# A change to a kernel

A Trainium2 kernel in raw Bass. Each change is traced through the code before it is run; then its result is given, and at the end why.

## The inputs

From the reference program:

~~~python
kernel_name = 'mk_vit_tower_postln_d1_tok_img768_r4_9e1d5a'
~~~

The reference program's inputs, by name, type and shape:

~~~text
x: float32 [16, 3, 64, 64]
L0_tok_W0: float32 [64, 48]
L0_tok_b0: float32 [64]
L0_tok_W1: float32 [64, 192]
L0_tok_b1: float32 [64]
L0_tok_W2: float32 [64, 768]
L0_tok_b2: float32 [64]
L0_tok_Wf: float32 [192, 192]
L0_tok_bf: float32 [192]
L0_tok_idx0: int32 [4096]
L0_tok_idx1: int32 [1024]
L0_tok_idx2: int32 [256]
L0_attn_Wq: float32 [192, 192]
L0_attn_Wk: float32 [192, 192]
L0_attn_Wv: float32 [192, 192]
L0_attn_Wo: float32 [192, 192]
L0_attn_Wg: float32 [192, 192]
L0_attn_lr_weight: float32 [12, 1, 192]
L0_attn_lr_bias: float32 [12, 1]
L0_attn_learnable_token_idx: float32 [16]
L0_attn_norm_weight: float32 [12, 16]
L0_attn_norm_bias: float32 [12, 16]
L0_attn_post_norm_weight: float32 [192]
L0_attn_post_norm_bias: float32 [192]
L0_attn_W1: float32 [12, 16, 64]
L0_attn_b1: float32 [12, 1, 64]
L0_attn_W2: float32 [12, 64, 16]
L0_attn_b2: float32 [12, 1, 16]
L0_ffn_w1: float32 [192, 96]
L0_ffn_b1: float32 [96]
L0_ffn_w2: float32 [96, 8]
L0_ffn_b2: float32 [8]
L0_ffn_down_w: float32 [8, 192, 256]
L0_ffn_down_b: float32 [8, 256]
L0_ffn_up_w: float32 [8, 256, 192]
L0_ffn_gamma: float32 [192]
L0_ffn_beta: float32 [192]
~~~

## The kernel

This version passes the check below. Parts that the changes do not touch are left out, as marked.

~~~python
import numpy as np
import concourse.bass as bass
from concourse import mybir
from contextlib import ExitStack
F32 = mybir.dt.float32
U32 = mybir.dt.uint32
ALU = mybir.AluOpType
ACT = mybir.ActivationFunctionType
AX = mybir.AxisListType.X
P = 128
B, T, W = 16, 256, 192
NH, D, F = 12, 16, 64
MB = 16
NS = T // MB
BH = P // MB
NU = NS * B // BH
WB = W - P
GP, CH, EMB = 16, 3, 64
SIDES = (64, 32, 16)
DIN = tuple(CH * (64 // s) ** 2 for s in SIDES)
# ... lines 21 to 23 left out
BANK = 512
NBANK = 8
EPS_INNER, EPS_LN, EPS_GATE = 1e-6, 1e-5, 1e-8
GELU_C, GELU_A, GELU_D = 0.79788456, 0.044715, 0.1070322243
def bcast(ap, axis, n):
    ap = ap.unsqueeze(axis)
    shape = list(ap.shape)
    shape[axis] = n
    return ap.broadcast_to(shape)
# ... lines 33 to 35 left out
    V = nc.vector
# ... lines 37 to 49 left out
def rsqrt_steps(tag):
    return [f"{tag}eps"] + inverse_root_steps(tag)
# ... lines 52 to 64 left out
def tokenizer(nc, A, hT, LR, ident):
# ... lines 66 to 79 left out
    with ExitStack() as ctx:
        sb = lambda name, shape, dt=F32: ctx.enter_context(nc.sbuf_tensor(name, shape, dt))
        sem = lambda name: ctx.enter_context(nc.semaphore(name))
# ... lines 83 to 86 left out
        G1 = sb("G1", [T1, GP * B * DIN[1]])
# ... lines 88 to 91 left out
        X2T = sb("X2T", [K2, GP // 2, B * T2])
# ... lines 93 to 118 left out
        with nc.Block() as block:
            @block.sync
            def _(sp):
                sp.dma_start(idx1[:], A["idx1"].bitcast(U32)).then_inc(idx_loaded, 16)
                sp.dma_start(idx2[:], A["idx2"].bitcast(U32)).then_inc(idx_loaded, 16)
                sp.dma_start(idx0[:].rearrange("p (t g) -> p t g", t=2),
                             A["idx0"].bitcast(U32).rearrange("(t p) g -> p t g", t=2)).then_inc(idx_loaded, 16)
                loads = [
# ... lines 127 to 134 left out
                for dst, src in loads:
                    sp.dma_start(dst, src).then_inc(weights_loaded, 16)
# ... lines 137 to 167 left out
            def _(pe):
# ... lines 169 to 219 left out
                def rates(i):
# ... lines 221 to 224 left out
                    nc.tensor.matmul(pb[0:NH, :], lrB[:], HB[:, i % 2, :], start=False, stop=True).then_inc(filled, 1)
# ... lines 226 to 238 left out
            def _(act):
                def job(k, out, in_, func=ACT.Copy, **kw):
                    act.wait_ge(filled, k + 1)
                    nc.scalar.activation(out, in_, func, **kw).then_inc(act_emptied, 1)
# ... lines 243 to 262 left out
            def _(dve):
# ... lines 264 to 299 left out
                dve.wait_ge(filled, J_LR + 1)
                nc.vector.tensor_scalar(LR[:], bank[J_LR % NBANK][:, 0:NU * NH], float(D), float(D),
                                        ALU.mult, ALU.add).then_inc(lr_steps, 1)
                dve.wait_ge(lr_steps, 1)
# ... lines 304 to 312 stand in the diff
PADDED = SLOTS + [None] * (-NJ % 4)
NP = len(PADDED)
# ... lines 315 to 326 stand in the diff
    if engine == "act":
        return ACT_STEPS.index(job) + 1
    return DVE_STEPS.index(DVE_OF.get(job, job)) + 1
def scan(nc, A, hT, attn, q_dram, LR, ident):
    with ExitStack() as ctx:
        sb = lambda name, shape: ctx.enter_context(nc.sbuf_tensor(name, shape, F32))
        two = lambda name, shape: [sb(f"{name}_{i}", shape) for i in range(2)]
        sem = lambda name: ctx.enter_context(nc.semaphore(name))
        HD, HF, HP = NH * D, NH * F, NH * P
        block_mask = sb("block_mask", [P, P])
# ... lines 337 to 349 stand in the diff
        hA, hB = two("hA", [P, P]), two("hB", [WB, P])
        QKV = sb("QKV", [P, 3 * W])
        K_bd, Q_bd = two("K_bd", [P, HP]), sb("Q_bd", [P, HP])
        KT, QT = sb("KT", [P, HP]), two("QT", [P, HP])
        M1T, M2T = two("M1T", [P, HP]), sb("M2T", [P, HP])
# ... lines 355 to 368 stand in the diff
        pe_filled, act_done, dve_done, pool_done = sem("pe_filled"), sem("act_done"), sem("dve_done"), sem("pool_done")
        h_loaded = [sem("h_loaded0"), sem("h_loaded1")]
        out_stored = [sem("out_stored0"), sem("out_stored1")]
        q_stored, first_projected, first_copied = sem("q_stored"), sem("first_projected"), sem("first_copied")
        done = {"act": act_done, "dve": dve_done}
# ... lines 374 to 381 left out
        def bank_of(s, job):
            return bank[(s.c * NP + SLOT_OF[job]) % NBANK]
        def act_at(s, name, back=0):
            return s.at(per["act"], ACT_STEPS.index(name) + 1, back)
        def dve_at(s, name, back=0):
            return s.at(per["dve"], DVE_STEPS.index(name) + 1, back)
        def pool_at(s, name, back=0):
            return s.at(per["pool"], POOL_STEPS.index(name) + 1, back)
        def pe_at(s, job, back=0):
            return s.at(NJ, SLOTS.index(job) + 1, back)
# ... lines 392 to 397 left out
        head = lambda ap, h, n: ap[:, h * n:(h + 1) * n]
        SPLIT = [(0, 2, 4, 6), (1, 3, 5, 7), (8, 10), (9, 11)]
        PLACE = {h: n for n, h in enumerate(h for hs in SPLIT for h in hs)}
        rows_of = lambda h: slice(F * (h % 2), F * (h % 2) + F)
        heads4 = lambda ap: ap.rearrange("p (h n) -> p h n", n=P)
        def split_view(ap, k):
            part = ap[:, 0:8 * P] if k < 2 else ap[:, 8 * P:]
            return part.rearrange("p (h two n) -> p two h n", two=2, n=P)[:, k % 2]
        def split_bank(pb, k):
            return pb[:, 0:len(SPLIT[k]) * P].rearrange("p (h n) -> p h n", n=P)
        def split_mask(m, k):
            return bcast(m[:, :], 1, len(SPLIT[k]))
        with nc.Block() as block:
            @block.sync
            def _(sp):
                w2v = A["W2"].rearrange("(q two) f d -> two f q d", two=2)
# ... lines 414 to 420 stand in the diff
                for k in range(2):
# ... lines 422 to 428 stand in the diff
                    sp.dma_start(hA[par][:], hT[row, 0:P, :].rearrange("u f k -> (u f) k")).then_inc(h_loaded[par], 16)
                    sp.dma_start(hB[par][:], hT[row, P:W, :].rearrange("u f k -> (u f) k")).then_inc(h_loaded[par], 16)
                def store_q(row):
                    sp.dma_start(q_dram[row, :, :].rearrange("u p k -> (u p) k"), QKV[:, 0:W]).then_inc(q_stored, 16)
                def first(s):
# ... lines 434 to 439 left out
                    sp.wait_ge(first_copied, 3)
                    store_q(slice(0, 1))
                    sp.wait_ge(act_done, act_at(s, "proj1"))
                    store_q(slice(1, 2))
                def body(s):
                    sp.wait_ge(pe_filled, pe_at(s, "proj1", 1))
                    load_h(bass.ds(s.i * 2 + (s.c + 2), 1), s.n)
                    sp.wait_ge(act_done, act_at(s, "proj1"))
# ... lines 448 to 451 left out
                def last(s):
                    sp.wait_ge(pool_done, pool_at(s, "out"))
                    sp.dma_start(attn[NU, :, :], out[s.p][:]).then_inc(out_stored[s.p], 16)
# ... lines 455 to 461 left out
            def _(pe):
                def free(s, job):
                    step, slot = PREV[SLOT_OF[job]]
                    prev = PADDED[slot]
                    r = READER[prev]
                    if not (isinstance(s.i, int) and s.c + step < 0):
                        pe.wait_ge(done[r], s.at(per[r], count_of(r, prev), -step))
                    return bank_of(s, job)
# ... lines 470 to 473 left out
                def proj(s):
                    pe.wait_ge(h_loaded[1 - s.n], s.i * 32 + 32 * ((s.c + 1) // 2 + 1))
                    for k in range(2):
                        projection(free(s, f"proj{k}"), k, 1 - s.n).then_inc(pe_filled, 1)
                def transposes(s, job, k, src, blocks):
                    pb = free(s, f"{job}{k}")
                    for m, h in enumerate(blocks):
                        q = nc.tensor.transpose(head(pb, m, P), head(src, h, P), ident[:])
                    q.then_inc(pe_filled, 1)
# ... lines 483 to 489 left out
                def w2T(s):
                    transposes(s, "w2T", 0, W2s[s.p], range(4))
                    transposes(s, "w2T", 1, W2s[s.p], range(4, 6))
                def m1(s):
                    pe.wait_ge(act_done, act_at(s, "kqT5"))
                    for k in range(3):
                        pb = free(s, f"m1{k}")
                        for m in range(4):
                            h = 4 * k + m
                            q = nc.tensor.matmul(head(pb, m, P), head(KT, h, P), head(QT[s.n], h, P), start=True, stop=True)
                        q.then_inc(pe_filled, 1)
# ... lines 501 to 520 stand in the diff
                        for m, h in enumerate(SPLIT[k]):
# ... lines 522 to 528 stand in the diff
                    pe.wait_ge(dve_done, dve_at(s, "attn3"))
                    def product(o, h):
                        nc.tensor.matmul(o, head(XbT[rows_of(h)], h // 2, P), head(W2s[s.p][rows_of(h)], h // 2, P),
                                         start=True, stop=False)
                        return nc.tensor.matmul(o, head(M2T, PLACE[h], P), head(G2bd[s.p], h, P), start=False, stop=True)
                    split_jobs(s, "z2b", product)
                def w2(s):
                    for k, qs in enumerate((range(4), range(4, 6))):
# ... lines 537 to 542 left out
                        if k == 1:
                            q = nc.tensor.matmul(pb[:, 2 * P:2 * P + HD], neg_last[:], G2[s.p][:], start=True, stop=True)
                        q.then_inc(pe_filled, 1)
                def skip(s, a, b=None):
# ... lines 547 to 602 stand in the diff
                pe.wait_ge(first_copied, 3)
                steps(pe, first, body, last)
            @block.scalar
            def _(act):
                def skip(s, a, b=None):
                    act.wait_ge(act_done, s.at(per["act"], ACT_STEPS.index(a)))
                    act.sem_inc(act_done, (ACT_STEPS.index(b) if b else len(ACT_STEPS)) - ACT_STEPS.index(a))
                def evac(s, job, dst, width=BANK, **kw):
                    act.wait_ge(pe_filled, pe_at(s, job))
                    nc.scalar.activation(dst, bank_of(s, job)[:, 0:width], ACT.Copy, **kw).then_inc(act_done, 1)
                def proj(s):
                    act.wait_ge(pool_done, pool_at(s, "t2"))
                    act.wait_ge(q_stored, s.at(16, 16))
                    for k in range(2):
                        evac(s, f"proj{k}", QKV[:, k * 288:(k + 1) * 288], 288)
                def kq(s):
                    for k in range(3):
                        evac(s, f"kqT{k}", KT[:, k * BANK:(k + 1) * BANK])
                    for k in range(3):
                        evac(s, f"kqT{3 + k}", QT[s.n][:, k * BANK:(k + 1) * BANK])
# ... lines 623 to 632 stand in the diff
                    if not (isinstance(s.i, int) and s.c == 1):
                        act.wait_ge(pool_done, pool_at(s, "zb_fold", 1))
                    for k in range(4):
                        act.wait_ge(pe_filled, pe_at(s, f"z2b{k}"))
                        nc.scalar.activation(split_view(Zb[:], k), split_bank(bank_of(s, f"z2b{k}"), k),
# ... lines 638 to 666 stand in the diff
                steps(act, first, body, last)
            @block.gpsimd
            def _(pool):
                TT = nc.gpsimd.tensor_tensor
                def skip(s, a, b=None):
                    pool.wait_ge(pool_done, s.at(per["pool"], POOL_STEPS.index(a)))
                    pool.sem_inc(pool_done, (POOL_STEPS.index(b) if b else len(POOL_STEPS)) - POOL_STEPS.index(a))
                def step(ins):
                    ins.then_inc(pool_done, 1)
# ... lines 676 to 688 left out
                def output(s):
                    pool.wait_ge(act_done, act_at(s, "z2b3"))
# ... lines 691 to 704 left out
                def first(s):
                    pool.wait_ge(first_copied, 3)
                    inputs(s)
                    skip(s, "b2_copy")
                def body(s):
                    pool.wait_ge(act_done, act_at(s, "proj1", 1))
                    pool.wait_ge(pe_filled, pe_at(s, "w11", 1))
                    inputs(s)
                    step(nc.gpsimd.tensor_copy(b2_copy[:], b2s[s.p][:]))
                    pool.wait_ge(out_stored[s.p], s.i * 16 + 16)
                    output(s)
                def last(s):
                    skip(s, "k_bd", "b2_copy")
# ... lines 718 to 724 stand in the diff
                def skip(s, a, b=None):
                    dve.wait_ge(dve_done, s.at(per["dve"], DVE_STEPS.index(a)))
                    dve.sem_inc(dve_done, (DVE_STEPS.index(b) if b else len(DVE_STEPS)) - DVE_STEPS.index(a))
                def own(s, name):
                    dve.wait_ge(dve_done, dve_at(s, name))
                def step(ins):
                    ins.then_inc(dve_done, 1)
                V = nc.vector
                by_head = lambda ap: ap.rearrange("p (h d) -> p h d", h=NH)
                stat = lambda k: bcast(st[:, k, :], 2, D)
                def halves(s, job, emit):
# ... lines 736 to 785 stand in the diff
                    step(V.scalar_tensor_tensor(by_head(zc[:]), stat(0), -1.0 / D, by_head(z[:]), ALU.mult, ALU.add))
                    own(s, "center")
                    step(V.tensor_tensor(zs[:], zc[:], zc[:], ALU.mult))
                    own(s, "square")
# ... lines 790 to 802 left out
                    own(s, "gx_xh")
                    step(V.tensor_reduce(st[:, 4, :], by_head(zs[:]), AX, ALU.add))
                    unit = s.i * (2 * NH) + (s.c - 1) * NH
# ... lines 806 to 812 stand in the diff
                    step(V.tensor_tensor(by_head(zc[:]), by_head(xh[:]), stat(4), ALU.mult))
                    step(V.scalar_tensor_tensor(by_head(g[:]), stat(3), -1.0 / D, by_head(g[:]), ALU.mult, ALU.add))
                    own(s, "sub1")
                    step(V.scalar_tensor_tensor(g[:], zc[:], -1.0 / D, g[:], ALU.mult, ALU.add))
                    own(s, "sub2")
                    step(V.tensor_tensor(by_head(G2[s.u][:]), by_head(g[:]), stat(5), ALU.mult))
                    own(s, "g2")
                    step(V.tensor_tensor(G2bd[s.u][:].rearrange("p (h b d) -> p h b d", h=NH, b=BH),
# ... lines 821 to 846 stand in the diff
                    made[0] += 1
                    if wait:
                        dve.wait_ge(consts_made, made[0])
                make(V.tensor_tensor(tok[:], tok[:], recip[:], ALU.add))
                make(V.tensor_scalar(tok[:], tok[:], 0.0, None, ALU.max))
# ... lines 852 to 867 stand in the diff
SIDE_PE = ["gate0", "gate1", "h2T0", "h2T1", "hidden", "oT0", "oT1", "logits", "h0", "h1"]
SIDE_ACT = ["square", "gate0", "gate1", "h2T0", "h2T1", "hidden", "oT0", "oT1", "exp"]
SIDE_POOL = ["query_beta", "gate_weight", "gate_bias", "xhat", "scale", "attention"]
# ... lines 871 to 873 left out
SIDE_DVE = (["i_mean", "i_center"] + [f"o_bn{j}" for j in range(GU)] + [f"h_bn{j}" for j in range(GU)] + ["i_var"]
# ... lines 875 to 888 left out
class Group:
    def __init__(self, i, c):
        self.i, self.c, self.par = i, c, c % 2
    def before(self, d):
        return Group(self.i, self.c - d)
    def loads(self, each):
# ... lines 895 to 911 left out
def layer_norm(nc, step, own, src, dst, stats, mv, rs, eps, tag):
    V = nc.vector
# ... lines 914 to 916 left out
    mean2, diff, m2, var = (mv[:, k, :] for k in range(4))
# ... lines 918 to 931 left out
def outputs(nc, A, hT, attn, q_dram, out_dram, ident):
    with ExitStack() as ctx:
        sb = lambda name, shape: ctx.enter_context(nc.sbuf_tensor(name, shape, F32))
        two = lambda name, shape: [sb(f"{name}_{i}", shape) for i in range(2)]
        sem = lambda name: ctx.enter_context(nc.semaphore(name))
        HR, GH, NS_ = W // 2, GU * NH, 2 * GU
# ... lines 938 to 947 left out
        sq, head_sum = sb("sq3", [P, GU, W]), sb("head_sum", [P, 2, GH])
# ... lines 949 to 952 left out
        var, rstd, root_tmp = sb("var", [P, GH + NS_]), sb("rstd", [P, GH + NS_]), sb("root_tmp", [P, GH + NS_])
# ... lines 954 to 972 left out
        pe_filled, act_done, dve_done, final_done = sem("m_pe_filled"), sem("m_act_done"), sem("m_dve_done"), sem("final_done")
        unit_pair = lambda pb: pb[:, 0:2 * W].rearrange("p (j n) -> p j n", j=2)
        heads = lambda t: t[:].rearrange("p u k -> p (u k)").rearrange("p (g d) -> p g d", d=D)
        def skipper(eng, counter, names):
            def skip(s, a, b):
                n = (names.index(b) if b else len(names)) - names.index(a)
                eng.wait_ge(counter, s.at(names, a) - 1)
                eng.sem_inc(counter, n)
            return skip
        with nc.Block() as block:
            @block.sync
            def _(sp):
                def load_rows(s):
                    for dst, src in ((O[s.par], attn[s.row(1, 1), :, :].rearrange("u p k -> p u k")),
                                     (Qr[s.par], q_dram[s.row(1), :, :].rearrange("u p k -> p u k"))):
                        sp.dma_start(dst[:], src).then_inc(rows_loaded[s.par], 16)
                def load_hT(s):
                    for dst, src in ((hA[s.par], hT[s.row(1), 0:P, :].rearrange("u f k -> f u k")),
                                     (hB[s.par], hT[s.row(1), P:W, :].rearrange("u f k -> f u k"))):
                        sp.dma_start(dst[:], src).then_inc(hT_loaded[s.par], 16)
# ... lines 993 to 996 left out
                for dst, src in ((WgA, A["Wg"][0:P, :]), (WgB, A["Wg"][P:W, :]), (WoA, A["Wo"][0:P, :]),
# ... lines 998 to 1000 left out
                    sp.dma_start(dst[:], src).then_inc(weights_loaded, 16)
                load_rows(Group(0, 1))
                load_hT(Group(0, 1))
                for dst, src in ((w1A[:], A["fw1"][0:P, :]), (w1B[0:WB, :], A["fw1"][P:W, :]), (w1B[WB:WB + 1, :], A["fb1"]),
                                 (w2r[0:HR, :], A["fw2"]), (w2r[HR:HR + 1, :], A["fb2"]),
                                 (rank[:], A["rank"].broadcast_to([P, E]))):
                    sp.dma_start(dst, src).then_inc(router_loaded, 16)
                dn = A["down"].rearrange("e h d -> h e d")
                for dst, src in ((downA[:].rearrange("p (e d) -> p e d", e=E), dn[0:P]),
# ... lines 1010 to 1013 left out
                    sp.dma_start(dst, src).then_inc(experts_loaded, 16)
# ... lines 1015 to 1029 left out
            def _(pe):
                skip = skipper(pe, side_pe, SIDE_PE)
                pe.sem_inc(side_pe, len(SIDE_PE))
                pe.sem_inc(pe_filled, len(MPE))
                pe.wait_ge(weights_loaded, 16 * 8)
                def transposes(src, names):
                    for name, (f0, f1) in zip(names, ((0, P), (P, W))):
                        for j in range(GU):
                            q = nc.tensor.transpose(turn[name][0:f1 - f0, j * P:(j + 1) * P], src[:, j, f0:f1], ident[:])
                        q.then_inc(side_pe, 1)
                def gate(s):
                    pe.wait_ge(hT_loaded[s.par], s.loads(2))
# ... lines 1042 to 1054 left out
                def hidden(s):
                    pe.wait_ge(side_act, s.at(SIDE_ACT, "h2T1"))
                    o = turn["hidden"][0:HR, :]
                    nc.tensor.matmul(o, w1A[:], H2TA[s.par][:], start=True, stop=False)
                    nc.tensor.matmul(o, w1B[:], H2TB[s.par][:], start=False, stop=True).then_inc(side_pe, 1)
                def oT(s):
                    pe.wait_ge(side_dve, s.at(SIDE_DVE, "bias"))
                    pe.wait_ge(side_act, s.at(SIDE_ACT, "hidden"))
# ... lines 1063 to 1083 left out
                def z(x, c):
                    prev = c - 2 if c >= 2 else c - 2 + EC
                    pe.wait_ge(act_done, x.at(MACT, f"z{prev}", 0 if c >= 2 else 1))
                    o, w = z_bank(c)[:, :], slice(c * P, (c + 1) * P)
                    nc.tensor.matmul(o, downA[:, w], H2TA[x.par][:], start=True, stop=False)
                    nc.tensor.matmul(o, downB[:, w], H2TB[x.par][:], start=False, stop=True).then_inc(pe_filled, 1)
                def y(x, e):
                    pe.wait_ge(act_done, x.at(MACT, f"z{2 * e + 1}"))
# ... lines 1092 to 1124 left out
            def _(act):
                skip = skipper(act, side_act, SIDE_ACT)
# ... lines 1127 to 1131 left out
                def square(s):
                    act.wait_ge(side_dve, s.at(SIDE_DVE, "i_center"))
                    nc.scalar.activation(sq[:], O[s.par][:], ACT.Square).then_inc(side_act, 1)
# ... lines 1135 to 1141 left out
                def hidden(s):
                    evac(s, "hidden", router[0:HR, :], turn["hidden"][0:HR, :], ACT.Gelu)
# ... lines 1144 to 1149 left out
                def body(s, has):
# ... lines 1151 to 1153 left out
                    for e in range(E):
                        if has[3]:
                            x = s.before(3)
                            for c in (2 * e, 2 * e + 1):
                                act.wait_ge(pe_filled, x.at(MPE, f"z{c}"))
                                prev = c // 2 - 2
                                act.wait_ge(pe_filled, x.at(MPE, f"y{prev}_1") if prev >= 0 else x.at(MPE, f"y{prev + E}_1", 1))
                                nc.scalar.activation(Z[:, c % 4, :], z_bank(c)[:, :], ACT.Gelu).then_inc(act_done, 1)
# ... lines 1162 to 1168 left out
            def _(pool):
                skip = skipper(pool, side_pool, SIDE_POOL)
# ... lines 1171 to 1176 left out
                def body(s, has):
# ... lines 1178 to 1182 left out
                    pool.wait_ge(rows_loaded[s.par], s.loads(2))
# ... lines 1184 to 1192 left out
                    pool.wait_ge(side_pool, s.at(SIDE_POOL, "scale"))
# ... lines 1194 to 1196 left out
            def _(dve):
                V = nc.vector
                skip = skipper(dve, side_dve, SIDE_DVE)
# ... lines 1200 to 1202 left out
                dve.sem_inc(dve_done, len(MDVE))
# ... lines 1204 to 1206 left out
                def own(s, name):
                    dve.wait_ge(side_dve, s.at(SIDE_DVE, name))
                def center(s):
                    dve.wait_ge(rows_loaded[s.par], s.loads(2))
# ... lines 1211 to 1214 left out
                def o_stats(s):
                    dve.wait_ge(side_pool, s.at(SIDE_POOL, "attention", 1))
# ... lines 1217 to 1222 left out
                def head_var(s):
                    dve.wait_ge(side_act, s.at(SIDE_ACT, "square"))
# ... lines 1225 to 1287 left out
                def expert(x, e):
# ... lines 1289 to 1291 left out
                    for j in range(GU):
                        if j % 2 == 0:
                            dve.wait_ge(pe_filled, x.at(MPE, f"y{e}_{j // 2}"))
                        if e > 0:
                            dve.wait_ge(dve_done, x.at(MDVE, f"y{e - 1}_{j}"))
                        V.scalar_tensor_tensor(a[:, j, :], y_bank[j // 2][:, (j % 2) * W:(j % 2 + 1) * W],
                                               gates[:, j * E + e:j * E + e + 1], (h if e == 0 else a)[:, j, :],
                                               ALU.mult, ALU.add).then_inc(dve_done, 1)
# ... lines 1300 to 1302 left out
                def moe_norm(x):
                    dve.wait_ge(dve_done, x.at(MDVE, MDVE[-1]))
# ... lines 1305 to 1348 left out
def build(nc, A, out):
    dram = lambda name, shape: nc.dram_tensor(name, shape, F32, kind="Internal").ap()
    hT = dram("hT", (NU + SPARE, W, P))
    attn = dram("attn", (NU + 1, P, W))
# ... lines 1353 to 1359 left out
def layouts(v):
# ... lines 1361 to 1365 left out
    for k in range(3):
        a[f"idx{k}"] = v[f"L0_tok_idx{k}"].reshape(GROUPS[k], GP)
        a[f"W{k}T"] = v[f"L0_tok_W{k}"].T
        a[f"b{k}"] = v[f"L0_tok_b{k}"].reshape(EMB, 1)
    a["WfT"], a["bf"] = v["L0_tok_Wf"].T, v["L0_tok_bf"].reshape(1, W)
    t = lambda n: v["L0_attn_" + n]
    a["lrT"], a["lrb"] = t("lr_weight").reshape(NH, W).T, t("lr_bias").reshape(1, NH)
# ... lines 1373 to 1379 stand in the diff
    a["fw1"], a["fb1"], a["fw2"], a["fb2"] = f("w1"), f("b1").reshape(1, W // 2), f("w2"), f("b2").reshape(1, E)
    a["down"], a["downb"], a["up"] = f("down_w"), f("down_b").reshape(1, E * DE), f("up_w").reshape(E * DE, W)
    a["gamma"], a["beta"] = f("gamma").reshape(1, W), f("beta").reshape(1, W)
    i = np.arange(P)
# ... lines 1384 to 1402 left out
~~~

## The check

Each version is built for the chip and then run in the instruction-level simulator with its race detector on. The run must end, and the outputs must be finite and agree with the reference within bounds. A version can fail by a data race, a semaphore race, a deadlock, NaN or inf, wrong values, a read of memory that it has not written, or a refusal by the build. The simulator fills memory that was never written with NaN and refuses most reads of bytes that still belong to an earlier tile.

## Change 1, to the kernel above

~~~diff
--- before.py
+++ after.py
@@ -304,9 +304,9 @@
                 nc.vector.reciprocal(LR[:], LR[:]).then_inc(lr_steps, 1)
                 dve.wait_ge(lr_steps, 2)
 SPARE = 3
-JOBS = [("attn", 4, "dve"), ("z2", 4, "dve"), ("kqT", 6, "act"), ("z2b", 4, "act"), ("w2", 2, "dve"), ("m1", 3, "dve"),
-        ("w2T", 2, "act"), ("gT", 3, "act"), ("proj", 2, "act"), ("gx", 2, "dve"), ("z1", 2, "dve"),
-        ("z1b", 2, "dve"), ("w1", 2, "dve"), ("xT", 2, "act"), ("xbT", 2, "act"), ("b1", 2, "dve")]
+JOBS = [("z2", 4, "dve"), ("attn", 4, "dve"), ("kqT", 6, "act"), ("z2b", 4, "act"), ("w2", 2, "dve"), ("m1", 3, "dve"),
+        ("gT", 3, "act"), ("z1", 2, "dve"), ("gx", 2, "dve"), ("proj", 2, "act"), ("g1", 2, "act"), ("w2T", 2, "act"),
+        ("z1b", 2, "dve"), ("w1", 2, "dve"), ("x2", 2, "act")]
 SLOTS = [f"{n}{i}" for n, k, _ in JOBS for i in range(k)]
 READER = {f"{n}{i}": r for n, k, r in JOBS for i in range(k)}
 NJ = len(SLOTS)
@@ -315,12 +315,11 @@
 SLOT_OF = {s: i for i, s in enumerate(PADDED) if s}
 PREV = previous_jobs([READER[s] if s else None for s in PADDED])
 ACT_STEPS = ([f"kqT{i}" for i in range(6)] + ["z2b0", "z2b1", "z2b2", "z2b3"]
-             + ["w2T0", "w2T1", "gT0", "gT1", "gT2", "proj0", "proj1", "sq", "tanh", "gelu_b", "xT0", "xT1", "xbT0", "xbT1"])
-DVE_STEPS = (["attn0", "attn1", "da", "attn2", "attn3"]
-             + ["z20", "z21", "z22", "z23", "z2_fold", "z2_bias", "mean", "center", "square", "var"] + rsqrt_steps("r_")
+             + ["gT0", "gT1", "gT2", "proj0", "proj1", "g10", "g11", "w2T0", "w2T1", "sq", "half", "tanh", "gelu_b", "x20", "x21"])
+DVE_STEPS = (["z20", "z21", "z22", "z23", "attn0", "attn1", "attn2", "attn3", "z2_fold", "z2_bias", "mean", "center", "square", "var"] + rsqrt_steps("r_")
              + ["xhat", "gxh0", "gxh", "s1", "gx_xh", "s2", "lr_rstd", "w20", "w21", "b2", "s2_xh", "sub1", "sub2", "g2", "g2_bd"]
-             + ["m10", "m11", "m12", "db", "dc", "dgelu", "gx0", "gx1", "z10", "z11", "cube", "arg"]
-             + ["z1b0", "z1b1", "x2", "w10", "w11", "b10", "b11"])
+             + ["m10", "m11", "m12", "da", "db", "dc", "dgelu", "gx0", "gx1", "z10", "z11", "cube", "arg"]
+             + ["z1b0", "z1b1", "gelu", "b1_sum", "b1", "w10", "w11"])
 POOL_STEPS = ["k_bd", "q_bd", "t0", "t1", "t2", "b2_copy", "zb_mask", "zb_half", "zb_quarter", "zb_fold", "out"]
 DVE_OF = {"w21": "b2"}
 def count_of(engine, job):
@@ -337,13 +336,13 @@
         neg_tril = sb("neg_tril", [P, P])
         neg_last = sb("neg_last", [P, P])
         tok = sb("tok", [P, MB])
-        half_last = sb("half_last", [P, 2])
+        last_col = sb("last_col", [P, 1])
         recip = sb("recip", [P, MB])
         lnw, lnb, lnw2 = sb("lnw", [P, HD]), sb("lnb", [P, HD]), sb("lnw2", [P, HD])
         WqkvA, WqkvB = sb("WqkvA", [P, 3 * W]), sb("WqkvB", [WB, 3 * W])
-        w2_small = sb("w2_small", [P, NH // 2, D])
+        w2_small, b1_small = sb("w2_small", [P, NH // 2, D]), sb("b1_small", [P, NH // 2])
         W1s = two("W1s", [P, HF])
-        b1s = two("b1s", [P, HF])
+        b1s = two("b1s", [P, NH // 2 * BH])
         W2s = two("W2s", [P, HP // 2])
         W2T = two("W2T", [P, HF])
         b2s = two("b2s", [P, HD])
@@ -355,14 +354,15 @@
         target, tt = two("target", [P, HD]), sb("tt", [P, HD])
         x, x_sq, arg, th = sb("x", [P, HF]), sb("x_sq", [P, HF]), sb("arg", [P, HF]), sb("th", [P, HF])
         tmp, dg = sb("tmp", [P, HF]), sb("dg", [P, HF])
+        x_half, X2T = sb("x_half", [P, HF]), two("X2Tr", [P, HF])
         X2 = two("X2", [P, HF])
-        X2T, XbT = two("X2Tr", [P, HF]), sb("XbT", [P, HF])
-        xb, X2b = sb("xb", [P, HF]), sb("X2b", [P, HF])
+        xb, XbT = sb("xb", [P, HF]), sb("XbT", [P, HF])
         Zm, Zb, b2_copy = sb("Zm", [P, HP]), sb("Zb", [P, HP]), sb("b2_copy", [P, HD])
         z, zc, zs, xh, g = sb("z", [P, HD]), sb("zc", [P, HD]), sb("zs", [P, HD]), sb("xh", [P, HD]), sb("g", [P, HD])
         st = sb("st", [P, 8, NH])
         G2, G2bd, GT = two("G2v", [P, HD]), two("G2bd", [P, HP]), sb("GT", [P, HP])
-        G1 = sb("G1v", [P, HF])
+        G1T, G1 = sb("G1T", [P, HF]), sb("G1v", [P, HF])
+        b1_sum = sb("b1_sum", [P, NH // 2 * BH])
         out = two("scan_out", [P, HD])
         bank = [ctx.enter_context(nc.psum_tensor(f"scan_bank{i}", [P, BANK], F32)) for i in range(NBANK)]
         consts_loaded, consts_made, state_made = sem("consts_loaded"), sem("consts_made"), sem("state_made")
@@ -414,7 +414,7 @@
                 loads = [(block_mask[:], A["block_mask"]), (neg_tril[:], A["triu_mask"]), (recip[:], A["recip"]),
                          (tok[:], A["learn"].broadcast_to([P, MB])),
                          (lnw[:], A["lnw"].broadcast_to([P, HD])), (lnb[:], A["lnb"].broadcast_to([P, HD])),
-                         (b1s[0][:], A["ab1"].broadcast_to([P, HF])), (b1s[1][:], A["ab1"].broadcast_to([P, HF])),
+                         (b1_small[:], A["ab1"]),
                          (b2s[0][:], A["ab2"].broadcast_to([P, HD])), (b2s[1][:], A["ab2"].broadcast_to([P, HD])),
                          (WqkvA[:], A["Wqkv"][0:P, :]), (WqkvB[:], A["Wqkv"][P:W, :]),
                          (w2_small[0:F], w2v[0]), (w2_small[F:P], w2v[1])]
@@ -422,7 +422,7 @@
                     for b in range(BH):
                         loads.append((W1s[k][b * D:(b + 1) * D, :].rearrange("p (h f) -> p h f", f=F),
                                       A["W1"].rearrange("h d f -> d h f")))
-                assert len(loads) == 14 + 2 * BH
+                assert len(loads) == 13 + 2 * BH
                 for dst, src in loads:
                     sp.dma_start(dst, src).then_inc(consts_loaded, 16)
                 def load_h(row, par):
@@ -501,20 +501,26 @@
                 def z1(s):
                     if not (isinstance(s.i, int) and s.c == 0):
                         pe.wait_ge(dve_done, dve_at(s, "w11", 1))
-                    by64(s, "z1", lambda o, h: nc.tensor.matmul(o, head(KT, h, P), head(W1s[s.n], h, F), start=True, stop=True))
+                    in_pairs(s, "z1", lambda o, h, **kw: nc.tensor.matmul(o, head(W1s[s.n], h, F), head(KT, h, P), **kw))
+                def in_pairs(s, job, *products):
+                    for k, qs in enumerate((range(4), range(4, 6))):
+                        pb = free(s, f"{job}{k}")
+                        for m, q2 in enumerate(qs):
+                            for n, product in enumerate(products):
+                                for par in range(2):
+                                    q = product(pb[rows_of(par), m * P:(m + 1) * P], 2 * q2 + par,
+                                                start=(n == 0), stop=(n == len(products) - 1))
+                        q.then_inc(pe_filled, 1)
                 def by64(s, job, product):
                     for k, hs in enumerate((range(8), range(8, 12))):
                         pb = free(s, f"{job}{k}")
                         for m, h in enumerate(hs):
                             q = product(head(pb, m, F), h)
                         q.then_inc(pe_filled, 1)
-                def xT(s):
-                    pe.wait_ge(dve_done, dve_at(s, "x2"))
-                    transposes(s, "xT", 0, X2[s.n], range(4))
-                    transposes(s, "xT", 1, X2[s.n], range(4, 6))
-                def xbT(s):
-                    transposes(s, "xbT", 0, X2b, range(4))
-                    transposes(s, "xbT", 1, X2b, range(4, 6))
+                def x2(s):
+                    pe.wait_ge(dve_done, dve_at(s, "gelu"))
+                    transposes(s, "x2", 0, X2T[s.n], range(4))
+                    transposes(s, "x2", 1, X2T[s.n], range(4, 6))
                 def split_jobs(s, job, product):
                     for k in range(4):
                         pb = free(s, f"{job}{k}")
@@ -522,7 +528,7 @@
                             q = product(head(pb, m, P), h)
                         q.then_inc(pe_filled, 1)
                 def attn2(s):
-                    pe.wait_ge(act_done, act_at(s, "xbT1", 1))
+                    pe.wait_ge(act_done, act_at(s, "gelu_b", 1))
                     split_jobs(s, "attn", lambda o, h: nc.tensor.matmul(
                         o, head(X2T[s.p][rows_of(h)], h // 2, P), head(XbT[rows_of(h)], h // 2, P), start=True, stop=True))
                 def z2b(s):
@@ -547,56 +553,51 @@
                     pe.wait_ge(pe_filled, s.at(NJ, SLOTS.index(a)))
                     pe.sem_inc(pe_filled, (SLOTS.index(b) if b else NJ) - SLOTS.index(a))
                 def first(s):
-                    skip(s, "attn0", "kqT0")
+                    skip(s, "z20", "kqT0")
                     kq(s)
                     skip(s, "z2b0", "m10")
                     m1(s)
+                    skip(s, "gT0", "z10")
+                    z1(s)
+                    skip(s, "gx0", "proj0")
+                    proj(s)
+                    skip(s, "g10", "w2T0")
                     w2T(s)
-                    skip(s, "gT0", "proj0")
-                    proj(s)
-                    skip(s, "gx0", "z10")
-                    z1(s)
-                    skip(s, "z1b0", "xT0")
-                    xT(s)
-                    xbT(s)
-                    skip(s, "b10")
+                    skip(s, "z1b0", "x20")
+                    x2(s)
                 def body(s):
-                    attn2(s)
                     split_jobs(s, "z2", lambda o, h: nc.tensor.matmul(
                         o, head(X2T[s.u][rows_of(h)], h // 2, P), head(W2s[s.u][rows_of(h)], h // 2, P), start=True, stop=True))
+                    attn2(s)
                     kq(s)
                     z2b(s)
                     w2(s)
                     m1(s)
-                    pe.wait_ge(dve_done, dve_at(s, "w21"))
-                    w2T(s)
                     pe.wait_ge(dve_done, dve_at(s, "g2_bd"))
                     for k in range(3):
                         transposes(s, "gT", k, G2bd[s.u], range(4 * k, 4 * k + 4))
+                    z1(s)
+                    pe.wait_ge(act_done, act_at(s, "gT2"))
+                    in_pairs(s, "gx", lambda o, h, **kw: nc.tensor.matmul(o, head(W2T[s.u], h, F), head(GT, h, P), **kw))
                     proj(s)
-                    pe.wait_ge(act_done, act_at(s, "gT2"))
-                    by64(s, "gx", lambda o, h: nc.tensor.matmul(o, head(GT, h, P), head(W2T[s.u], h, F), start=True, stop=True))
-                    z1(s)
                     pe.wait_ge(dve_done, dve_at(s, "gx1"))
-                    def product(o, h):
-                        nc.tensor.matmul(o, head(QT[s.u], h, P), head(W1s[s.u], h, F), start=True, stop=False)
-                        return nc.tensor.matmul(o, head(M1T[s.u], h, P), head(G1, h, F), start=False, stop=True)
-                    by64(s, "z1b", product)
+                    transposes(s, "g1", 0, G1T, range(4))
+                    transposes(s, "g1", 1, G1T, range(4, 6))
+                    pe.wait_ge(dve_done, dve_at(s, "w21"))
+                    w2T(s)
+                    pe.wait_ge(act_done, act_at(s, "g11"))
+                    in_pairs(s, "z1b", lambda o, h, **kw: nc.tensor.matmul(o, head(W1s[s.u], h, F), head(QT[s.u], h, P), **kw),
+                             lambda o, h, **kw: nc.tensor.matmul(o, head(G1, h, F), head(M1T[s.u], h, P), **kw))
                     by64(s, "w1", lambda o, h: nc.tensor.matmul(o, head(K_bd[s.u], h, P), head(G1, h, F), start=True, stop=True))
-                    xT(s)
-                    pe.wait_ge(act_done, act_at(s, "gelu_b"))
-                    xbT(s)
-                    for k, c in enumerate((slice(0, BANK), slice(BANK, HF))):
-                        pb = free(s, f"b1{k}")
-                        nc.tensor.matmul(pb[:, 0:c.stop - c.start], neg_last[:], G1[:, c],
-                                         start=True, stop=True).then_inc(pe_filled, 1)
+                    x2(s)
                 def last(s):
+                    skip(s, "z20", "attn0")
                     attn2(s)
-                    skip(s, "z20", "z2b0")
+                    skip(s, "kqT0", "z2b0")
                     z2b(s)
-                pe.wait_ge(consts_loaded, 16 * (14 + 2 * BH))
-                pe.wait_ge(consts_made, 5)
-                pe.wait_ge(state_made, 9)
+                pe.wait_ge(consts_loaded, 16 * (13 + 2 * BH))
+                pe.wait_ge(consts_made, 4)
+                pe.wait_ge(state_made, 11)
                 pe.wait_ge(h_loaded[0], 32)
                 for k in range(2):
                     projection(bank[k], k, 0).then_inc(first_projected, 1)
@@ -623,10 +624,11 @@
                 def wide(s, job, dst, **kw):
                     evac(s, f"{job}0", dst[:, 0:BANK], **kw)
                     evac(s, f"{job}1", dst[:, BANK:HF], HF - BANK, **kw)
-                def first_layer(s):
-                    proj(s)
+                def square(s):
                     act.wait_ge(dve_done, dve_at(s, "z11"))
                     nc.scalar.activation(x_sq[:], x[:], ACT.Square).then_inc(act_done, 1)
+                    nc.scalar.activation(x_half[:], x[:], ACT.Copy, scale=0.5).then_inc(act_done, 1)
+                def tanh(s):
                     act.wait_ge(dve_done, dve_at(s, "arg"))
                     nc.scalar.activation(th[:], arg[:], ACT.Tanh, scale=GELU_C).then_inc(act_done, 1)
                 def z2b(s):
@@ -638,29 +640,32 @@
                                              ACT.Copy).then_inc(act_done, 1)
                 def first(s):
                     kq(s)
-                    skip(s, "z2b0", "w2T0")
+                    skip(s, "z2b0", "proj0")
+                    proj(s)
+                    skip(s, "g10", "w2T0")
                     wide(s, "w2T", W2T[s.p])
-                    skip(s, "gT0", "proj0")
-                    first_layer(s)
-                    skip(s, "gelu_b", "xT0")
-                    wide(s, "xT", X2T[s.n], scale=0.5)
-                    wide(s, "xbT", XbT)
+                    square(s)
+                    tanh(s)
+                    skip(s, "gelu_b", "x20")
+                    wide(s, "x2", X2[s.n])
                 def body(s):
                     kq(s)
                     z2b(s)
-                    wide(s, "w2T", W2T[s.p])
                     for k in range(3):
                         evac(s, f"gT{k}", GT[:, k * BANK:(k + 1) * BANK])
-                    first_layer(s)
+                    proj(s)
+                    wide(s, "g1", G1)
+                    wide(s, "w2T", W2T[s.p])
+                    square(s)
+                    tanh(s)
                     act.wait_ge(dve_done, dve_at(s, "z1b1"))
-                    nc.scalar.activation(X2b[:], xb[:], ACT.Gelu_apprx_tanh).then_inc(act_done, 1)
-                    wide(s, "xT", X2T[s.n], scale=0.5)
-                    wide(s, "xbT", XbT)
+                    nc.scalar.activation(XbT[:], xb[:], ACT.Gelu_apprx_tanh).then_inc(act_done, 1)
+                    wide(s, "x2", X2[s.n])
                 def last(s):
                     skip(s, "kqT0", "z2b0")
                     z2b(s)
-                act.wait_ge(state_made, 9)
-                nc.scalar.activation(X2b[:], xb[:], ACT.Gelu_apprx_tanh).then_inc(first_copied, 1)
+                act.wait_ge(state_made, 11)
+                nc.scalar.activation(XbT[:], xb[:], ACT.Gelu_apprx_tanh).then_inc(first_copied, 1)
                 for k in range(2):
                     act.wait_ge(first_projected, k + 1)
                     nc.scalar.activation(QKV[:, k * 288:(k + 1) * 288], bank[k][:, 0:288], ACT.Copy).then_inc(first_copied, 1)
@@ -718,7 +723,7 @@
                     step(nc.gpsimd.tensor_copy(b2_copy[:], b2s[s.p][:]))
                     pool.wait_ge(out_stored[s.p], 16 * (NU // 2 + 1))
                     output(s)
-                pool.wait_ge(consts_loaded, 16 * (14 + 2 * BH))
+                pool.wait_ge(consts_loaded, 16 * (13 + 2 * BH))
                 steps(pool, first, body, last)
             @block.vector
             def _(dve):
@@ -736,50 +741,54 @@
                     for k, c in enumerate((slice(0, BANK), slice(BANK, HF))):
                         dve.wait_ge(pe_filled, pe_at(s, f"{job}{k}"))
                         step(emit(c, bank_of(s, f"{job}{k}")[:, 0:c.stop - c.start]))
-                def attention(s, banks):
-                    for k in banks:
+                def attention(s):
+                    for k in range(4):
                         dve.wait_ge(pe_filled, pe_at(s, f"attn{k}"))
                         n0 = PLACE[SPLIT[k][0]] * P
                         step(V.scalar_tensor_tensor(heads4(M2T[:, n0:n0 + len(SPLIT[k]) * P]),
                                                     split_bank(bank_of(s, f"attn{k}"), k), 1.0,
                                                     split_mask(neg_tril, k), ALU.add, ALU.mult))
-                def diagonal(s, job, fold, dst, b2):
-                    for k in range(4):
-                        dve.wait_ge(pe_filled, pe_at(s, f"{job}{k}"))
-                        step(V.tensor_tensor(split_view(Zm[:], k), split_bank(bank_of(s, f"{job}{k}"), k),
-                                             split_mask(block_mask, k), ALU.mult))
-                    own(s, f"{job}3")
-                    step(V.tensor_reduce(z[:], Zm[:].rearrange("p (h b d) -> p h d b", h=NH, b=BH), AX, ALU.add))
-                    own(s, fold)
-                    step(V.tensor_tensor(dst, z[:], b2[:], ALU.add))
                 def first(s):
-                    skip(s, "attn0", "m10")
+                    skip(s, "z20", "m10")
                     m1(s)
-                    skip(s, "db", "z10")
-                    first_layer(s)
-                    skip(s, "z1b0", "x2")
-                    x2(s)
-                    skip(s, "w10")
+                    skip(s, "da", "z10")
+                    hidden(s)
+                    argument(s)
+                    skip(s, "z1b0", "gelu")
+                    gelu(s)
+                    skip(s, "b1_sum")
                 def m1(s):
                     for k in range(3):
                         dve.wait_ge(pe_filled, pe_at(s, f"m1{k}"))
                         step(V.scalar_tensor_tensor(heads4(M1T[s.n][:, k * BANK:(k + 1) * BANK]),
                                                     heads4(bank_of(s, f"m1{k}")[:, :]), 1.0,
                                                     bcast(neg_tril[:, :], 1, 4), ALU.add, ALU.mult))
-                def first_layer(s):
-                    halves(s, "z1", lambda c, pb: V.tensor_tensor(x[:, c], pb, b1s[s.n][:, c], ALU.add))
+                def with_bias(s, job, dst, par):
+                    def add(c, pb):
+                        pair = lambda ap: ap.rearrange("p (n k) -> p n k", k=MB)
+                        n = slice(c.start // MB, c.stop // MB)
+                        return V.tensor_tensor(pair(dst[:, c]), pair(pb), bcast(b1s[par][:, n], 2, MB), ALU.add)
+                    halves(s, job, add)
+                def hidden(s):
+                    with_bias(s, "z1", x, s.n)
+                def argument(s):
                     dve.wait_ge(act_done, act_at(s, "sq"))
                     step(V.tensor_scalar(tmp[:], x_sq[:], GELU_A, 1.0, ALU.mult, ALU.add))
                     own(s, "cube")
                     step(V.tensor_tensor(arg[:], tmp[:], x[:], ALU.mult))
-                def x2(s):
+                def gelu(s):
                     dve.wait_ge(act_done, act_at(s, "tanh"))
-                    step(V.scalar_tensor_tensor(X2[s.n][:], th[:], 1.0, x[:], ALU.add, ALU.mult))
+                    step(V.scalar_tensor_tensor(X2T[s.n][:], th[:], 1.0, x_half[:], ALU.add, ALU.mult))
                 def body(s):
-                    attention(s, (0, 1))
-                    step(V.tensor_scalar(tmp[:], x_sq[:], GELU_D, GELU_C, ALU.mult, ALU.add))
-                    attention(s, (2, 3))
-                    diagonal(s, "z2", "z2_fold", z[:], b2s[s.u])
+                    for k in range(4):
+                        dve.wait_ge(pe_filled, pe_at(s, f"z2{k}"))
+                        step(V.tensor_tensor(split_view(Zm[:], k), split_bank(bank_of(s, f"z2{k}"), k),
+                                             split_mask(block_mask, k), ALU.mult))
+                    attention(s)
+                    own(s, "z23")
+                    step(V.tensor_reduce(z[:], Zm[:].rearrange("p (h b d) -> p h d b", h=NH, b=BH), AX, ALU.add))
+                    own(s, "z2_fold")
+                    step(V.tensor_tensor(z[:], z[:], b2s[s.u][:], ALU.add))
                     own(s, "z2_bias")
                     step(V.tensor_reduce(st[:, 0, :], by_head(z[:]), AX, ALU.add))
                     own(s, "mean")
@@ -806,7 +815,7 @@
                     step(V.scalar_tensor_tensor(st[:, 5, :], st[:, 2, :], float(D) ** 0.5, LR[:, bass.ds(unit, NH)],
                                                 ALU.mult, ALU.mult))
                     halves(s, "w2", lambda c, pb: V.scalar_tensor_tensor(
-                        W2s[s.p][:, c], pb, half_last[:, 0:1], W2s[s.p][:, c], ALU.mult, ALU.add))
+                        W2s[s.p][:, c], pb, last_col[:, 0:1], W2s[s.p][:, c], ALU.mult, ALU.add))
                     dve.wait_ge(pool_done, pool_at(s, "b2_copy"))
                     step(V.tensor_tensor(b2s[s.p][:], bank_of(s, "w21")[:, 2 * P:2 * P + HD], b2s[s.p][:], ALU.add))
                     own(s, "lr_rstd")
@@ -821,26 +830,30 @@
                                          bcast(by_head(G2[s.u][:]), 2, BH),
                                          bcast(block_mask[:].rearrange("p (b d) -> p b d", b=BH), 1, NH), ALU.mult))
                     m1(s)
+                    step(V.tensor_scalar(tmp[:], x_sq[:], 2 * GELU_D, 2 * GELU_C, ALU.mult, ALU.add))
+                    own(s, "da")
                     step(V.scalar_tensor_tensor(tmp[:], th[:], 1.0, tmp[:], ALU.subtract, ALU.mult))
                     own(s, "db")
-                    step(V.tensor_tensor(tmp[:], tmp[:], X2[s.u][:], ALU.mult))
+                    step(V.tensor_tensor(tmp[:], tmp[:], X2T[s.u][:], ALU.mult))
                     own(s, "dc")
                     step(V.scalar_tensor_tensor(dg[:], th[:], 1.0, tmp[:], ALU.add, ALU.subtract))
                     own(s, "dgelu")
-                    halves(s, "gx", lambda c, pb: V.scalar_tensor_tensor(G1[:, c], pb, 0.5, dg[:, c], ALU.mult, ALU.mult))
-                    first_layer(s)
+                    halves(s, "gx", lambda c, pb: V.scalar_tensor_tensor(G1T[:, c], pb, 0.5, dg[:, c], ALU.mult, ALU.mult))
+                    hidden(s)
+                    argument(s)
                     dve.wait_ge(act_done, act_at(s, "gelu_b", 1))
-                    halves(s, "z1b", lambda c, pb: V.tensor_tensor(xb[:, c], pb, b1s[s.u][:, c], ALU.add))
-                    x2(s)
+                    with_bias(s, "z1b", xb, s.u)
+                    gelu(s)
+                    step(V.tensor_reduce(b1_sum[:], G1T[:].rearrange("p (n k) -> p n k", k=MB), AX, ALU.add))
+                    own(s, "b1_sum")
+                    step(V.scalar_tensor_tensor(b1s[s.u][:], b1_sum[:], last_col[:, 0:1], b1s[s.u][:], ALU.mult, ALU.add))
                     halves(s, "w1", lambda c, pb: V.scalar_tensor_tensor(
-                        W1s[s.u][:, c], pb, half_last[:, 1:2], W1s[s.u][:, c], ALU.mult, ALU.add))
-                    halves(s, "b1", lambda c, pb: V.tensor_tensor(b1s[s.u][:, c], pb, b1s[s.u][:, c], ALU.add))
+                        W1s[s.u][:, c], pb, last_col[:, 0:1], W1s[s.u][:, c], ALU.mult, ALU.add))
                 def last(s):
-                    attention(s, (0, 1))
-                    skip(s, "da", "attn2")
-                    attention(s, (2, 3))
-                    skip(s, "z20")
-                dve.wait_ge(consts_loaded, 16 * (14 + 2 * BH))
+                    skip(s, "z20", "attn0")
+                    attention(s)
+                    skip(s, "z2_fold")
+                dve.wait_ge(consts_loaded, 16 * (13 + 2 * BH))
                 made = [0]
                 def make(ins, wait=True):
                     ins.then_inc(consts_made, 1)
@@ -852,16 +865,17 @@
                 make(V.scalar_tensor_tensor(neg_tril[:].rearrange("p (b k) -> p b k", b=BH),
                                             neg_tril[:].rearrange("p (b k) -> p b k", b=BH), -1.0,
                                             bcast(tok[:, :], 1, BH), ALU.mult, ALU.mult))
-                make(V.tensor_scalar(half_last[:, 0:1], tok[:, MB - 1:MB], -0.5, None, ALU.mult))
-                make(V.tensor_scalar(half_last[:, 1:2], tok[:, MB - 1:MB], -1.0, None, ALU.mult))
-                V.tensor_scalar(neg_last[:], block_mask[:], half_last[:, 1:2], None, ALU.mult).then_inc(state_made, 1)
+                make(V.tensor_scalar(last_col[:], tok[:, MB - 1:MB], -1.0, None, ALU.mult))
+                V.tensor_scalar(neg_last[:], block_mask[:], last_col[:, 0:1], None, ALU.mult).then_inc(state_made, 1)
                 for k in range(2):
                     V.tensor_copy(W2s[k][:].rearrange("p (q b d) -> p q b d", q=NH // 2, b=BH),
                                   bcast(w2_small[:], 2, BH)).then_inc(state_made, 1)
+                    V.tensor_copy(b1s[k][:].rearrange("p (q b) -> p q b", b=BH),
+                                  bcast(b1_small[:], 2, BH)).then_inc(state_made, 1)
                 V.tensor_tensor(lnw2[:], lnw[:], lnw[:], ALU.mult).then_inc(state_made, 1)
                 for t in (X2T[1], xb, X2[1], G2bd[1], G2[1]):
                     V.memset(t[:], 0.0).then_inc(state_made, 1)
-                dve.wait_ge(state_made, 9)
+                dve.wait_ge(state_made, 11)
                 steps(dve, first, body, last)
 GU = 4
 NG = NU // GU
@@ -1373,7 +1387,7 @@
     a["Wqkv"] = np.concatenate([t("Wq"), t("Wk"), t("Wv")], axis=1)
     a["learn"] = t("learnable_token_idx").reshape(1, MB)
     a["lnw"], a["lnb"] = t("norm_weight").reshape(1, W), t("norm_bias").reshape(1, W)
-    a["ab1"], a["ab2"] = t("b1").reshape(1, NH * F), t("b2").reshape(1, NH * D)
+    a["ab1"], a["ab2"] = t("b1").reshape(NH // 2, 2 * F).T, t("b2").reshape(1, NH * D)
     a["W1"], a["W2"], a["Wg"], a["Wo"] = t("W1"), t("W2"), t("Wg"), t("Wo")
     a["pw"], a["pb"] = t("post_norm_weight").reshape(1, W), t("post_norm_bias").reshape(1, W)
     f = lambda n: v["L0_ffn_" + n]
~~~

### Trace

1. The hunks in order.
 - JOBS, ACT_STEPS and DVE_STEPS are rewritten.
 - SBUF: `half_last` becomes `last_col`. `b1_small`, `x_half`, `G1T` and `b1_sum` are added, `b1s` shrinks, `X2b` goes.
 - Loads: 13 + 2·BH on `consts_loaded`.
 - PE: `in_pairs`, `x2` and `g1` are added. z1, gx and z1b swap operands. The xT, xbT and b1 jobs go, and `attn2` waits on `gelu_b`.
 - ACT: `half` and `g1` are added; gelu writes `XbT` directly; `x2` is evacuated to `X2`.
 - DVE: z2 comes before attn, `da` moves after m1, the bias is broadcast, b1 is a reduction.
 - Setup: `consts_made` 4, `state_made` 11. Layout: `ab1` is transposed.

2. Slots. z2 0-3, attn 4-7, kqT 8-13, z2b 14-17, w2 18-19, m1 20-22, gT 23-25, z1 26-27, gx 28-29, proj 30-31, g1 32-33, w2T 34-35, z1b 36-37, w1 38-39, x2 40-41. That is NJ = 42 and NP = 44. PE `body` issues z2, attn2, kq, z2b, w2, m1, gT, z1, gx, proj, g1, w2T, z1b, w1, x2, which is SLOTS order, so `pe_at` names the right fill. Two trips advance 88 slots, 0 mod 8, so the banks repeat. `previous_jobs` is left out. If it finds the last real job in a bank, then attn2 and attn3 (slots 6, 7) pass the pads 42-43 and land on w2T0 and w2T1.

3. Step lists. ACT `body`: kqT, z2b, gT, proj, g1, w2T, sq, half, tanh, gelu_b, x20, x21, exactly ACT_STEPS. DVE `body`: z2, attn, fold, bias, the norm, w2 and b2, the inner gradient, m1, da, db, dc, dgelu, gx, z1, cube, arg, z1b, gelu, b1_sum, b1, w1, matching DVE_STEPS where printed.

4. Does the loop deadlock? PE g1 needs DVE gx1, which needs PE gx, earlier on PE. PE w2T (slots 34, 35) needs z10 and z11 read by DVE; that follows gx and needs only PE z1. ACT sq needs w2T evacuated and z11. DVE `argument` needs sq. PE z1b needs ACT g11, before w2T on ACT. PE x2 needs DVE gelu, which needs tanh. No cycle appears.

5. First trip. PE skips z20→kqT0, z2b0→m10, gT0→z10, gx0→proj0, g10→w2T0, z1b0→x20, covering all 42 slots. ACT does kq, skip z2b0→proj0, proj, skip g10→w2T0, w2T, square, tanh, skip gelu_b→x20, x2. DVE skips z20→m10, da→z10, z1b0→gelu, b1_sum→end. PE z1 waits for w20 and b2, both counted by the first DVE skip. The last trip skips z20→attn0 on PE and DVE and kqT0→z2b0 on PE and ACT; each engine's remaining work follows its list.

6. Parities. `load_h` of row c+2 goes to `s.n` and proj reads `1 - s.n`, so n = p = c mod 2 and u is the other. z2 reads `X2T[s.u]`, written by gelu in body c-1; PE waited for that in `x2`. attn reads `X2T[s.p]`, two bodies old, and is issued before gelu overwrites `X2T[s.n]`. DVE reaches gelu only after reading attn from PSUM.

7. Is `X2`, now written by ACT, ready for w2? The w2 operand lines are left out. Under the parities, the `X2[1]` memset and `G2[s.p]` point to `X2[s.p]`, from body c-2. Slot 18's predecessor is slot 10, kqT2, an ACT job of this body, and its count lies beyond every earlier x21. That closes it for either parity.

8. `XbT` loses its PE round trip. ACT gelu_b overwrites it after `act.wait_ge(dve_done, dve_at(s, "z1b1"))`, which follows PE z1b, which follows attn and z2b on PE, so their reads are over. The first value comes from `xb` zeros after `state_made` 11, and PE waits for `first_copied` 3. The next attn2 waits for `gelu_b` one trip back. DVE overwrites `xb` only after that same gelu_b.

9. `x_half` is written by ACT between sq and tanh. gelu waits for tanh, whose count includes half. Rewriting `x` in the next trip therefore follows half's read, and rewriting `x_half` waits for the new z11, after the old gelu.

10. `da` reads `x_sq` from the previous trip: that trip's DVE waited for sq, and the overwriting sq waits for z11, issued after da. `own(s, "da")` orders db.

11. `in_pairs` puts two 64-row outputs at partitions 0 and 64. z1b issues start par 0, start par 1, add par 0, add par 1. Could the second start erase the first? The Trainium skill's PSUM page says `first_mm` clears bits over the bank only in the written quadrants; par 0 uses quadrants 0-1 and par 1 uses 2-3. A later column group's start clears bits of groups already finished, whose data stays. This closes.

12. Algebra. z1 becomes W1ᵀ·KT, the transpose of the old product; z1b uses G1ᵀ·M1T and gx uses W2T with GT swapped, likewise. Columns are q·128 + b·16 + k. `with_bias` takes n = 0..31 and 32..47, which is q·8 + b, matching `b1s` as (q b). `ab1` row par·64 + f, column q equals b1[2q+par, f]. X2T = (th+1)·x/2, so da doubles both constants and dc keeps its product; the W2 scale moves from -0.5 to -1.

13. b1: the old block sum times -tok[last] equals `b1_sum * last_col`. G1T's gx writes precede `own(s, "cube")`, so the reduction reads settled data. `own(s, "b1_sum")` guards the sum. b1s[u] is updated after z1b read it and read as b1s[n] in the next trip, after that trip's own waits such as `own(s, "z23")`.

14. `G1` is written by ACT from g1; z1b and w1 follow the g11 wait. Its overwrite needs PE g1, after the previous w1. `G1T` is rewritten after PE gx, which follows the previous g1 transposes.

15. Counters. Loads: 13 plus 16. `consts_made`: add, max, neg_tril, last_col = 4. `state_made`: neg_last 1, W2s and b1s 4, lnw2 1, memsets 5 = 11. SBUF shrinks by about 2.4 KiB per partition.

16. W2s[p]: z2b reads it on PE before w2, and w2T waits for w21. K_bd reuse by GpSimd waits for w11 one trip back. Both hold after the reorder.

17. No fault was found. The riskiest new access is w2's read of ACT-written `X2`, closed by the bank wait on kqT2; the left-out w2 lines and `previous_jobs` remain the residue. The forecast is that the check passes.

Verdict before the run: it passes the check (chance of passing: 86 in 100).

### Result

The version passed the check.

## Why change 1 passed

A near version failed with a data race:

~~~text
RaceCondition: Single-core race (core 0)
READ(Zm) without proper synchronization with prior op WRITE(Zm) which is DVE instruction #63, but this READ is only synchronized with DVE instructions through #62.
Prior Instruction I-2298 : DVE TensorTensor wait:S[pe_filled]>=R[DVE_tmp_2295] out=[dt.float32@Zm_set:[[1536, 128], [256, 4], [1, 128]]] in=[dt.float32@scan_bank4_set:[[512, 128], [1, 512]], dt.float32@block_mask_set:[[128, 128], [0, 4], [1, 128]]] op=AluOpType.mult  update:S[dve_done]++1
[cut]
~~~

From that version to this one:

~~~diff
--- before.py
+++ after.py
@@ -786,4 +786,5 @@
                                              split_mask(block_mask, k), ALU.mult))
                     attention(s)
+                    own(s, "z23")
                     step(V.tensor_reduce(z[:], Zm[:].rearrange("p (h b d) -> p h d b", h=NH, b=BH), AX, ALU.add))
                     own(s, "z2_fold")
~~~

The place most easily broken is the fold of `Zm`. The change dissolves `diagonal`, whose `own(s, f"{job}3")` stood directly before the reduction, and puts `attention(s)` between the four masked writes and the `V.tensor_reduce` that reads all of `Zm`. The waits in `attention` are on `pe_filled`, so they order PSUM fills and say nothing about `Zm`. `own(s, "z23")` waits on `dve_done` for the fourth step of the trip, which covers z20 to z23.

The near version lacks only that line. Its message names DVE #63, a `Zm` write from `scan_bank4`, as unsynchronized with the reading op. z20 is slot 0, and (1 × 44 + 0) mod 8 = 4, so this is likely z20 in trip 1. #62 is likely the preceding gelu, the last DVE step that the `skip(s, "b1_sum")` wait of `first` covers.

The deciding rule comes from the message: a DVE read needs a wait or an explicit drain covering the earlier DVE write. The VectorE page agrees that the DRAIN does not make a same-engine read-after-write safe. That page also measured one intervening DVE op removing the stale read, and four attention steps stand between the last `Zm` write and the fold, so whether the near version would read stale data on a chip is not shown here.

The trace in hindsight. The forecast was right. The fold of `Zm` was never examined, though: step 13 mentions `own(s, "z23")` only as a guard for `b1s`, and step 17 names the read of `X2` as riskiest, while the near run shows the `Zm` read depending on one line. Step 13's check of `b1_sum` is the same kind of test, applied elsewhere. Step 2 assumes how `previous_jobs` treats pads, and step 7 infers the left-out w2 operands; the pass settles both doubts for the simulator only. Step 11 on the two 64-row outputs and steps 8 to 10 on reordered buffers agree with the printed code.

To carry over. When a helper is dissolved and its DVE steps reordered, check that the wait on `dve_done` that stood before each read of its buffer still stands there; waits on `pe_filled` by the steps moved in between do not replace it where PE, as here, did not wait for the buffer's DVE writes before those fills.
